# A change to a kernel

A Trainium2 kernel in raw Bass. Each change is traced through the code before it is run; then its result is given, and at the end why.

## The inputs

From the reference program:

~~~python
kernel_name = 'mk_adaln_ffn_d1_seqx_r8_67c5cd'
~~~

The reference program's inputs, by name, type and shape:

~~~text
x: float32 [64, 32, 512]
cond_512: float32 [64, 64]
L0_cond_weights: float32 [4, 32, 32, 3]
L0_cond_biases: float32 [4, 32]
L0_cond_mod_w: float32 [4, 32, 64]
L0_cond_mod_b: float32 [4, 32]
L0_ffn_lora_A: float32 [8, 16, 512]
L0_ffn_lora_B: float32 [8, 512, 16]
L0_ffn_W: float32 [512, 512]
L0_ffn_bias: float32 [512]
L0_ffn_lora_weights: float32 [8]
~~~

## The kernel

This version passes the check below. Parts that the changes do not touch are left out, as marked.

~~~python
from contextlib import ExitStack
import numpy as np
import concourse.bass as bass
from concourse import mybir
F32 = mybir.dt.float32
F32R = mybir.dt.float32r
ALU = mybir.AluOpType
ACT = mybir.ActivationFunctionType
B, C, L = 64, 32, 512
LAYERS, K, STYLE = 4, 3, 64
RANKS = 128
P = 128
POS = P // C
J = L // POS
OCT = 8
QUAD = 4
NOCT = B // OCT
HALVES = OCT // QUAD
TAPS = 6
SCALE = 1.0 / float(np.sqrt(C * K ** 2))
LORA_SCALE = 32 / 16
EPS = 1e-8
SPLIT = [(1, 0), (0, 1), (0, 0)]
BLUR = [1 / 8, 3 / 8, 3 / 8, 1 / 8]
W0T, W2T, W1F, W0F, W1T, W2F, W3F = range(7)
def build(nc, wpack, style, cols, lora_a, lora_b, wt, bias, x_blocks, x_edges, x_rows, out):
    ctx = ExitStack()
    with ctx:
        def sb(name, shape, dtype=F32):
            return ctx.enter_context(nc.sbuf_tensor(name, shape, dtype))
        def pair(name, shape):
            return [sb(f"{name}_hi", shape, F32R), sb(f"{name}_lo", shape, F32R)]
        def pb(name, shape):
            return ctx.enter_context(nc.psum_tensor(name, shape, F32))
        def sem(name):
            return ctx.enter_context(nc.semaphore(name))
        w_sb = sb("w_sb", [P, 7, K * C])
        style_sb = sb("style_sb", [STYLE, LAYERS * P + B])
        cols_sb = sb("cols_sb", [P, 9])
        lora_a_sb = sb("lora_a_sb", [P, J, POS])
# ... lines 41 to 48 left out
        blur3r = sb("blur3r", [P, TAPS * C])
        s0t = sb("s0t", [P, 8 * C])
# ... lines 51 to 55 left out
        s0f = sb("s0f", [P, 12 * C])
        s2f = sb("s2f", [P, 12 * C])
        s1f = sb("s1f", [P, 16 * C])
        s3f = sb("s3f", [P, 10 * C])
        w3_taps = sb("w3_taps", [P, 2, C])
        sty = sb("sty", [P, LAYERS, B])
        sty2 = sb("sty2", [P, LAYERS, B])
        root = sb("root", [P, LAYERS, B])
        root01 = sb("root01", [P, B])
        dem1 = sb("dem1", [P, B])
        dem2 = sb("dem2", [P, B])
        dem3 = sb("dem3", [P, B])
        eps_col = sb("eps_col", [P, 1])
        act_warm = sb("act_warm", [P, 1])
        wsq = sb("wsq", [C, LAYERS, K, POS, C])
        sc_t = sb("sc_t", [P, B])
        sc_v = sb("sc_v", [P, B])
        sc_y0 = sb("sc_y0", [P, B])
        bs_y0 = sb("bs_y0", [P, B])
        bs_v = sb("bs_v", [P, B])
        bs_t = sb("bs_t", [P, B])
        bs_end = sb("bs_end", [P, B])
        out_scale = sb("out_scale", [P, B // QUAD])
        out_const = sb("out_const", [P, B // QUAD])
# ... lines 80 to 82 left out
        full_y0 = sb("full_y0", [P, 2, OCT, C])
# ... lines 84 to 90 left out
        e_t = sb("e_t", [P, 8, B])
# ... lines 92 to 105 left out
        ones = sb("ones", [P, P])
        ps_y = [pb(f"ps_y{h}", [P, L]) for h in range(HALVES)]
        ps_z = [pb(f"ps_z{h}", [P, L]) for h in range(HALVES)]
        ps_av = pb("ps_av", [P, L])
        ps_ay0 = pb("ps_ay0", [P, L])
        ps_h = pb("ps_h", [P, L])
        ps_h4 = pb("ps_h4", [P, L])
        LORA_BANK = [ps_h, ps_h4, ps_y[1], ps_y[0]]
        e_dram = nc.dram_tensor("edge_rows", [2, 2 * POS, B, C], F32, kind="Internal").ap()
        ld_style = sem("ld_style")
        ld_cols = sem("ld_cols")
        ld_w = sem("ld_w")
        ld_xe = sem("ld_xe")
        ld_wt = sem("ld_wt")
# ... lines 120 to 129 left out
        strip_t = sem("strip_t")
        strip_s1t = sem("strip_s1t")
        split_high = sem("split_high")
        split_low = sem("split_low")
        strip_f = sem("strip_f")
# ... lines 135 to 137 left out
        demod_in = sem("demod_in")
        squared = sem("squared")
# ... lines 140 to 144 left out
        dem_mm = sem("dem_mm")
        rooted = sem("rooted")
        lora_mm = sem("lora_mm")
        lora_added = sem("lora_added")
# ... lines 149 to 155 left out
        edge_mm = sem("edge_mm")
        e_stage = sem("e_stage")
# ... lines 158 to 163 left out
        at_ready = sem("at_ready")
# ... lines 165 to 169 left out
        ay0_full = sem("ay0_full")
# ... lines 171 to 185 left out
        block = ctx.enter_context(nc.Block())
        def window(strip, first, n=POS):
            return strip[:, first * C:(first + n) * C]
        def over_c(t, n=C):
            return t.unsqueeze(2).broadcast_to([P, OCT, n])
        def every_other(t, q, k0):
            return t[q, :].rearrange("c (k o) -> c k o", o=C)[:, k0:min(k0 + 5, TAPS):2, :]
        def repeated(kind):
            return w_sb[0:C, kind, :].rearrange("c (k o) -> c k o", o=C).unsqueeze(2).broadcast_to([C, K, POS, C])
        @block.sync
        def _(sp):
            sp.dma_start(style_sb[:, :], style).then_inc(ld_style, 16)
            sp.dma_start(w_sb[:, :, :].rearrange("p k f -> p (k f)"), wpack).then_inc(ld_w, 16)
            sp.dma_start(x_edge[:, :, :], x_edges).then_inc(ld_xe, 16)
            sp.dma_start(w_eff[:, :, :].rearrange("p q o -> p (q o)"), wt).then_inc(ld_wt, 16)
            sp.wait_ge(zeroed, 1)
            for h in range(HALVES):
                sp.dma_start(x_half[h][:, :, 1:1 + J], x_blocks[:, h * QUAD:(h + 1) * QUAD, :]).then_inc(ld_x[h], 16)
            for h in range(HALVES):
                sp.dma_start(r_half[h][:, :], x_rows[h * P:(h + 1) * P, :]).then_inc(ld_r[h], 16)
            def shift_taps(n):
                sp.wait_ge(h_ready, n + 1)
                sp.dma_start(taps[C:P, :, 1, :, :], taps[0:P - C, :, 0, :, :]).then_inc(taps_in, 16)
                sp.dma_start(taps[0:3 * C, 1:3, 3, :, :], taps[C:P, 0:2, 0, :, :]).then_inc(taps_in, 16)
            shift_taps(0)
            sp.wait_ge(e_rows, 1)
            for side in range(2):
                sp.dma_start(e_dram[side].rearrange("k b c -> b k c"),
                             e_out[side * B:(side + 1) * B, :, :].bitcast(F32)
                             .rearrange("b a (q c) -> b (a q) c", q=POS)).then_inc(edge_written, 16)
            def octet(i, last):
                for h in range(HALVES):
                    sp.wait_ge(y_low[h], i + 1)
                    sp.dma_start(y_half[h][0:P:P - 1, :, :, :, :].bitcast(F32).rearrange("s a q b c -> s (a q) (b c)"),
                                 e_dram[:, :, bass.ds(i * OCT + h * QUAD, QUAD), :].rearrange("s k b c -> s k (b c)")
                                 ).then_inc(ends_in[h], 16)
                    if not last:
                        sp.wait_ge(conv_mm[h], i + 1)
                        sp.dma_start(x_half[h][:, :, 1:1 + J],
                                     x_blocks[:, bass.ds((i + 1) * OCT + h * QUAD, QUAD), :]).then_inc(ld_x[h], 16)
                if not last:
                    shift_taps(i + 1)
                for h in range(HALVES):
                    sp.wait_ge(o_ready[h], i + 1)
                    sp.dma_start(out[bass.ds((i * HALVES + h) * P, P), :], o_half[h][:, :]).then_inc(stored[h], 16)
                    if not last:
                        sp.dma_start(r_half[h][:, :],
                                     x_rows[bass.ds(((i + 1) * HALVES + h) * P, P), :]).then_inc(ld_r[h], 16)
            sp.wait_ge(edge_written, 32)
            with sp.Fori(0, NOCT - 1) as i:
                octet(i, False)
            octet(NOCT - 1, True)
            for h in range(HALVES):
                sp.wait_ge(stored[h], 16 * NOCT)
        @block.gpsimd
        def _(pool):
# ... lines 242 to 250 left out
            def low_strip(k):
                full, (high, low) = strips[k]
                pool.wait_ge(split_high, k + 1)
                nc.gpsimd.tensor_tensor(low[:, :], full[:, :], high[:, :].bitcast(F32),
                                        ALU.subtract).then_inc(split_low, 1)
                pool.wait_ge(split_low, k + 1)
            pool.wait_ge(zeroed, 1)
            pool.wait_ge(ld_w, 16)
            def place(strip, kind):
                for p in range(POS):
                    q = slice(p * C, (p + 1) * C)
                    nc.gpsimd.tensor_copy(strip[q, p * C:(p + K) * C], w_sb[q, kind, :]).then_inc(strip_t, 1)
            place(s2t, W2T)
            pool.wait_ge(strip_t, POS)
            pool.wait_ge(ld_xe, 16)
            pool.wait_ge(sty_ready, 1)
            nc.gpsimd.tensor_tensor(e_x[:, :, :], x_edge[:, :, :], sty[:, 0:1, :].broadcast_to([P, 4, B]),
                                    ALU.mult).then_inc(e_in, 1)
            pool.wait_ge(e_in, 1)
            place(s0t, W0T)
            pool.wait_ge(strip_t, 2 * POS)
            for k in range(2):
                nc.gpsimd.tensor_scalar(w1_blur[:, k, :], w_sb[:, W1F, :], 2.0 * BLUR[k], None,
                                        ALU.mult).then_inc(blur1_step, 1)
            pool.wait_ge(blur1_step, 2)
            for j in range(len(BLUR)):
# ... lines 277 to 291 left out
            for q in range(POS):
# ... lines 293 to 295 left out
                pool.wait_ge(w_low, q + 1)
            pool.wait_ge(lora_added, POS)
            for k in range(2):
                nc.gpsimd.tensor_tensor(w_part[:, k, :], w_eff[:, 2 * k, :], w_eff[:, 2 * k + 1, :],
# ... lines 300 to 304 left out
            def octet(i):
                for h in range(HALVES):
                    pool.wait_ge(ld_r[h], 16 * (i + 1))
                    nc.gpsimd.tensor_tensor(r_half[h][:, :], r_half[h][:, :], bias_sb[:, :],
                                            ALU.add).then_inc(r_biased[h], 1)
                    pool.wait_ge(r_biased[h], i + 1)
# ... lines 311 to 313 left out
        def _(act):
            act.dma_start(cols_sb[:, :], cols).then_inc(ld_cols, 16)
            act.dma_start(lora_b_sb[:, :], lora_b).then_inc(ld_lora_b, 16)
            act.dma_start(lora_a_sb[:, :, :].rearrange("r j q -> r (j q)"), lora_a).then_inc(ld_lora_a, 16)
            act.dma_start(bias_sb[:, :], bias.broadcast_to([P, L])).then_inc(ld_bias, 16)
            act.wait_ge(zeroed, 1)
            nc.scalar.activation(act_warm[:, :], eps_col[:, :], ACT.Sqrt)
            act.wait_ge(ld_cols, 16)
            nc.scalar.mul(coef[:, :], cols_sb[:, 8:9], LORA_SCALE).then_inc(coef_ready, 1)
            act.wait_ge(coef_ready, 1)
            act.wait_ge(ld_lora_b, 16)
            nc.scalar.activation(lora_bc[:, :], lora_b_sb[:, :], ACT.Copy, scale=coef[:, 0:1]).then_inc(lora_ready, 1)
            def place(strip, at, src, n):
                for p in range(POS):
                    q = slice(p * C, (p + 1) * C)
                    nc.scalar.activation(strip[q, at(p) * C:(at(p) + n) * C].rearrange("c (k o) -> c k o", o=C),
                                         src(p, q), ACT.Copy).then_inc(strip_f, 1)
            def shift_taps(n):
                act.wait_ge(h_ready, n + 1)
                for q, rows, src, blocks in ((2, slice(64, P), slice(0, 64), slice(0, 3)),
                                             (2, slice(0, 64), slice(64, P), slice(1, 3)),
                                             (3, slice(96, P), slice(0, 32), slice(0, 3)),
                                             (1, slice(0, 32), slice(96, P), slice(1, 3))):
                    before = slice(blocks.start - 1, blocks.stop - 1) if blocks.start else blocks
                    nc.scalar.activation(taps[rows, blocks, q, :, :].rearrange("p g b c -> p g (b c)"),
                                         taps[src, before, 0, :, :].rearrange("p g b c -> p g (b c)"),
                                         ACT.Copy).then_inc(taps_moved, 1)
            def high(full, parts, full_sem, high_sem, n):
                act.wait_ge(full_sem, n + 1)
                nc.scalar.activation(parts[0][:, :, :, :], full[:, :, :, :], ACT.Copy).then_inc(high_sem, 1)
            def high_w(q):
                act.wait_ge(lora_added, q + 1)
                nc.scalar.activation(w_pair[0][:, q, :], w_eff[:, q, :], ACT.Copy).then_inc(w_high, 1)
            act.wait_ge(ld_w, 16)
            place(s0f, lambda p: p + 3, lambda p, q: w_sb[q, W0F, :].rearrange("c (k o) -> c k o", o=C), K)
            act.wait_ge(dem_mm, 1)
            nc.scalar.activation(root[:, 2, :], ps_av[:, 2 * B:3 * B], ACT.Sqrt, bias=eps_col[:, :]).then_inc(rooted, 1)
            act.wait_ge(blur3_ready, 1)
            for p in range(POS):
                q = slice(p * C, (p + 1) * C)
                nc.scalar.activation(w3_taps[q, :, :],
                                     blur3r[q, :].rearrange("c (k o) -> c k o", o=C)[:, 3 - p:6 - p:2, :],
                                     ACT.Copy).then_inc(w3_ready, 1)
            for l, kind in ((3, W3F), (0, W0F), (1, W1T)):
                nc.scalar.activation(wsq[:, l, :, :, :], repeated(kind), ACT.Square).then_inc(squared, 1)
            act.wait_ge(dem_mm, 2)
            nc.scalar.activation(root[:, 0:2, :].rearrange("p l b -> p (l b)"), ps_z[1][:, 0:2 * B],
                                 ACT.Sqrt, bias=eps_col[:, :])
            nc.scalar.activation(root[:, 3, :], ps_z[1][:, 3 * B:4 * B], ACT.Sqrt,
                                 bias=eps_col[:, :]).then_inc(rooted, 1)
            act.wait_ge(blur1r_ready, 1)
            for p in range(POS):
                q = slice(p * C, (p + 1) * C)
                first = {0: -2, 1: -1, 2: -1, 3: 0}[p]
                nc.scalar.activation(s1t[q, (first + 4) * C:(first + 7) * C].rearrange("c (k o) -> c k o", o=C),
                                     every_other(blur1r, q, 4 - p + 2 * first), ACT.Copy).then_inc(strip_s1t, 1)
            act.wait_ge(blur1_step, 2 + len(BLUR))
            place(s1f, lambda p: 2 * p + 2, lambda p, q: blur1[q, :].rearrange("c (k o) -> c k o", o=C), TAPS)
            act.wait_ge(strip_t, POS)
            nc.scalar.activation(s2t_pair[0][:, :], s2t[:, :], ACT.Copy).then_inc(split_high, 1)
            place(s2f, lambda p: p + 3, lambda p, q: w_sb[q, W2F, :].rearrange("c (k o) -> c k o", o=C), K)
            act.wait_ge(strip_t, 2 * POS)
            nc.scalar.activation(s0t_pair[0][:, :], s0t[:, :], ACT.Copy).then_inc(split_high, 1)
            act.wait_ge(strip_s1t, POS)
            nc.scalar.activation(s1t_pair[0][:, :], s1t[:, :], ACT.Copy).then_inc(split_high, 1)
            place(s3f, lambda p: p // 2 + 3, lambda p, q: every_other(blur3r, q, 3 - p + 2 * (p // 2 - 1)), 3)
# ... lines 380 to 385 left out
            high(full_v, a_v, av_full, av_high, 1)
            def octet(i, walk=True, start=True):
                first = isinstance(i, int) and i == 0
                for h in range(HALVES):
                    if h == 0 and walk and not first:
                        high(full_v, a_v, av_full, av_high, i + 1)
                    act.wait_ge(conv_mm[h], i + 1)
                    if not first:
                        act.wait_ge(z_mm[h], i)
                    nc.scalar.activation(y_half[h][:, 0, :, :, :].rearrange("j q b c -> j b q c"),
                                         ps_y[h][:, :].rearrange("j (b q c) -> j b q c", b=QUAD, q=POS),
# ... lines 397 to 409 left out
        def _(dve):
            done = [0]
            def link(ins):
                done[0] += 1
                ins.then_inc(ve, 1)
                dve.wait_ge(ve, done[0])
            V = nc.vector
            dve.wait_ge(ld_w, 16)
            w2 = repeated(W2F)
            V.tensor_tensor(wsq[:, 2, :, :, :], w2, w2, ALU.mult).then_inc(demod_in, 1)
            dve.wait_ge(sty_mm, 1)
            dve.wait_ge(ld_cols, 16)
            for l in range(LAYERS):
                last = V.tensor_scalar(sty[:, l, :], ps_z[0][:, l * B:(l + 1) * B], cols_sb[:, l:l + 1], SCALE,
                                       ALU.add, ALU.mult)
            last.then_inc(sty_ready, 1)
            dve.wait_ge(sty_ready, 1)
            V.tensor_tensor(sty2[:, :, :], sty[:, :, :], sty[:, :, :], ALU.mult).then_inc(demod_in, 1)
            def blur(j, *kernels, signal=None):
                for dst, kind, gain in kernels:
                    part = dst[:, j * C:(j + K) * C]
                    last = V.scalar_tensor_tensor(part, w_sb[:, kind, :], gain * BLUR[j], part, ALU.mult, ALU.add)
                if signal is None:
                    link(last)
                else:
                    last.then_inc(signal, 1)
            dve.wait_ge(zeroed, 1)
            blur(0, (blur3r, W3F, 1.0))
            V.tensor_scalar(bs_end[:, :], sty[:, 2, :], cols_sb[:, 5:6], -2.0 * BLUR[0], ALU.mult, ALU.mult)
            blur(1, (blur3r, W3F, 1.0))
            V.tensor_scalar(bs_v[:, :], sty[:, 2, :], cols_sb[:, 5:6], 2.0, ALU.mult, ALU.mult)
            blur(2, (blur3r, W3F, 1.0))
            V.tensor_scalar(bs_t[:, :], sty[:, 3, :], cols_sb[:, 6:7], None, ALU.mult)
            blur(3, (blur3r, W3F, 1.0), signal=blur3_ready)
            V.tensor_tensor(sc_v[:, :], sty[:, 2, :], sty[:, 1, :], ALU.mult)
            dve.wait_ge(rooted, 1)
            link(V.reciprocal(dem2[:, :], root[:, 2, :]))
            link(V.tensor_tensor(sc_t[:, :], sty[:, 3, :], dem2[:, :], ALU.mult))
            def start_taps(col):
                for slot in range(2):
                    last = V.tensor_tensor(full_t[:, slot, :, :],
                                           w3_taps[:, slot, :].unsqueeze(1).broadcast_to([P, OCT, C]),
                                           over_c(sc_t[:, col]), ALU.mult)
                last.then_inc(at_full, 1)
            def low(full, parts, high_sem, ready, n):
                dve.wait_ge(high_sem, n)
                V.tensor_tensor(parts[1][:, :, :, :], full[:, :, :, :], parts[0][:, :, :, :].bitcast(F32),
                                ALU.subtract).then_inc(ready, 1)
            dve.wait_ge(w3_ready, POS)
            start_taps(slice(0, OCT))
            blur(0, (blur1r, W1T, 2.0))
            dve.wait_ge(rooted, 2)
            V.tensor_tensor(root01[:, :], root[:, 0, :], root[:, 1, :], ALU.mult)
            blur(1, (blur1r, W1T, 2.0))
            blur(2, (blur1r, W1T, 2.0))
            blur(3, (blur1r, W1T, 2.0), signal=blur1r_ready)
            def scale_av(col):
                V.tensor_tensor(full_v[:, :, :, :], ps_av[:, :].rearrange("p (s b c) -> p s b c", s=2, b=OCT),
                                sc_v[:, col].unsqueeze(1).unsqueeze(3).broadcast_to([P, 2, OCT, C]),
                                ALU.mult).then_inc(av_full, 1)
            def scale_ay0(col):
                V.tensor_tensor(full_y0[:, :, :, :], ps_ay0[:, :].rearrange("p (s b c) -> p s b c", s=2, b=OCT),
                                sc_y0[:, col].unsqueeze(1).unsqueeze(3).broadcast_to([P, 2, OCT, C]),
                                ALU.mult).then_inc(ay0_full, 1)
            def scale_h(col):
                V.tensor_tensor(taps[:, 0:2, 0, :, :], ps_h[:, :].rearrange("p (s b c) -> p s b c", s=2, b=OCT),
                                sty[:, 0, col].unsqueeze(1).unsqueeze(3).broadcast_to([P, 2, OCT, C]), ALU.mult)
                V.tensor_tensor(taps[0:C, 2, 0, :, :], ps_h4[0:C, 0:OCT * C].rearrange("p (b c) -> p b c", b=OCT),
                                sty[0:C, 0, col].unsqueeze(2).broadcast_to([C, OCT, C]),
                                ALU.mult).then_inc(h_ready, 1)
            def add_lora(q):
                dve.wait_ge(lora_mm, q + 1)
                dve.wait_ge(ld_wt, 16)
                V.tensor_tensor(w_eff[:, q, :], w_eff[:, q, :], LORA_BANK[q][:, :], ALU.add).then_inc(lora_added, 1)
            dve.wait_ge(av_mm, 1)
            scale_av(slice(0, OCT))
            V.reciprocal(dem1[:, :], root[:, 1, :])
            link(V.reciprocal(sc_y0[:, :], root01[:, :]))
            link(V.tensor_scalar(bs_y0[:, :], dem1[:, :], cols_sb[:, 4:5], None, ALU.mult))
            V.tensor_copy(e_y0[:, 0:7:3, :], bs_y0[:, :].unsqueeze(1).broadcast_to([P, 3, B]))
            dve.wait_ge(edge_mm, 1)
            two = [P, 2, B]
            y0_left, y0_right = e_y0[:, 2:6:3, :], e_y0[:, 1:5:3, :]
            for k, dst in ((0, y0_left), (1, y0_right)):
                last = V.tensor_tensor(dst, ps_y[0][:, 2 * k * B:2 * (k + 1) * B].rearrange("p (k b) -> p k b", b=B),
                                       sc_y0[:, :].unsqueeze(1).broadcast_to(two), ALU.mult)
            link(last)
            for dst in (y0_left, y0_right):
                last = V.tensor_tensor(dst, dst, bs_y0[:, :].unsqueeze(1).broadcast_to(two), ALU.add)
            last.then_inc(e_stage, 1)
            add_lora(0)
            dve.wait_ge(ay0_mm, 1)
            scale_ay0(slice(0, OCT))
            add_lora(1)
            add_lora(2)
            def end_stage(dst, src, scale, shift):
                eight = [P, 8, B]
                link(V.tensor_tensor(dst[:, :, :], src[:, :].rearrange("p (k b) -> p k b", b=B),
                                     scale[:, :].unsqueeze(1).broadcast_to(eight), ALU.mult))
                return V.tensor_tensor(dst[:, :, :], dst[:, :, :], shift[:, :].unsqueeze(1).broadcast_to(eight),
                                       ALU.add)
            dve.wait_ge(edge_mm, 2)
            link(end_stage(e_v, ps_z[0], sc_v, bs_v))
            V.tensor_tensor(e_v[0:C, 0, :], e_v[0:C, 0, :], bs_end[0:C, :], ALU.add)
            V.tensor_tensor(e_v[P - C:P, 7, :], e_v[P - C:P, 7, :], bs_end[P - C:P, :],
                            ALU.add).then_inc(e_stage, 1)
            dve.wait_ge(h_mm, 1)
            dve.wait_ge(taps_zeroed, 1)
            scale_h(slice(0, OCT))
            start_taps(slice(OCT, 2 * OCT))
            add_lora(3)
            dve.wait_ge(edge_mm, 3)
            end_stage(e_t, ps_z[1], sc_t, bs_t).then_inc(e_stage, 1)
            low(full_t, a_t, at_high, at_ready, 1)
            V.reciprocal(dem3[:, :], root[:, 3, :])
            dve.wait_ge(edge_mm, 4)
            link(V.tensor_copy(e_const[:, :], ps_z[0][:, B:2 * B]))
            V.tensor_tensor(e_diff[:, :, :], ps_z[0][:, 0:3 * B].rearrange("p (k b) -> p k b", b=B)[:, 0:3:2, :],
                            e_const[:, :].unsqueeze(1).broadcast_to(two), ALU.subtract).then_inc(e_stage, 1)
            link(V.tensor_tensor(const_rep[:, :], e_const[:, :], dem3[:, :], ALU.mult))
            dve.wait_ge(av_mm, 2)
            scale_av(slice(OCT, 2 * OCT))
            low(full_v, a_v, av_high, av_ready, 1)
            dve.wait_ge(turned_mm, 1)
            link(V.tensor_copy(e_out[:, 0, :], ps_z[1][:, 0:P]))
            V.tensor_tensor(e_out[:, 1, :], ps_z[1][:, 0:P], e_out[:, 0, :].bitcast(F32),
                            ALU.subtract).then_inc(e_rows, 1)
            for r in range(QUAD):
# ... lines 538 to 541 left out
            def copy_w_total():
                dve.wait_ge(wtot_mm, 1)
                V.tensor_copy(w_total[:, :], ps_z[0][:, :]).then_inc(wtot_copied, 1)
                dve.wait_ge(wtot_copied, 1)
            def octet(i, walk=True, start=True):
                def col(n):
                    return slice(n * OCT, (n + 1) * OCT) if isinstance(n, int) else bass.ds(n * OCT, OCT)
                def row(t, h):
                    return t[:, bass.ds(i * HALVES + h, 1)]
                def add_const(h):
                    dve.wait_ge(r_biased[h], i + 1)
                    V.scalar_tensor_tensor(r_half[h][:, :], w_total[:, :], row(out_const, h), r_half[h][:, :],
                                           ALU.mult, ALU.add).then_inc(r_const[h], 1)
                def y_low_part(h):
                    dve.wait_ge(y_high[h], i + 1)
                    V.tensor_tensor(y_half[h][:, 1, :, :, :].rearrange("j q b c -> j b q c"),
                                    ps_y[h][:, :].rearrange("j (b q c) -> j b q c", b=QUAD, q=POS),
                                    y_half[h][:, 0, :, :, :].bitcast(F32).rearrange("j q b c -> j b q c"),
                                    ALU.subtract).then_inc(y_low[h], 1)
# ... lines 561 to 580 left out
                for h in range(HALVES):
# ... lines 582 to 585 left out
                    V.scalar_tensor_tensor(o_half[h][:, :], ps_z[h][:, :], row(out_scale, h), r_half[h][:, :],
                                           ALU.mult, ALU.add).then_inc(o_ready[h], 1)
                    if start and h == 0:
                        low(full_t, a_t, at_high, at_ready, i + 2)
# ... lines 590 to 595 left out
        def _(pe):
            mm = nc.tensor.matmul
            def keep_warm(n):
                for _ in range(n):
                    mm(ps_ay0[:, :], warm[:, 0:P], warm[:, :], start=True, stop=True)
            pe.wait_ge(warm_ready, 1)
            keep_warm(5)
            pe.wait_ge(ld_style, 16)
            for l in range(LAYERS):
                last = mm(ps_z[0][:, l * B:(l + 1) * B], style_sb[:, l * P:(l + 1) * P],
                          style_sb[:, LAYERS * P:], start=True, stop=True)
            last.then_inc(sty_mm, 1)
            def lora(q):
                mm(LORA_BANK[q][:, :], lora_a_sb[:, :, q], lora_bc[:, :],
                   start=True, stop=True).then_inc(lora_mm, 1)
            keep_warm(7)
            pe.wait_ge(demod_in, 2)
            def sum_squares(dst, l):
                for k in range(K):
                    last = mm(dst[:, l * B:(l + 1) * B], wsq[:, l, k, :, :].rearrange("i r o -> i (r o)"),
                              sty2[0:C, l, :], start=(k == 0), stop=(k == K - 1))
                return last
            sum_squares(ps_av, 2).then_inc(dem_mm, 1)
            pe.wait_ge(lora_ready, 1)
            pe.wait_ge(ld_lora_a, 16)
            lora(0)
            def walk(dst, *terms):
                passes = [(strip[pw], first, state[pm], slot) for strip, first, state, slot in terms
                          for pw, pm in (SPLIT if len(strip) == 2 else [(0, 0)])]
                for k, (strip, first, state, slot) in enumerate(passes):
                    last = mm(dst, window(strip, first), state[:, slot, :, :].rearrange("p b c -> p (b c)"),
                              start=(k == 0), stop=(k == len(passes) - 1))
                return last
            one, two = slice(0, OCT * C), slice(OCT * C, 2 * OCT * C)
            def walk_t_to_v(s2t_pair=s2t_pair, a_t=a_t):
                walk(ps_av[:, one], (s2t_pair, 0, a_t, 1))
                walk(ps_av[:, two], (s2t_pair, 2, a_t, 0)).then_inc(av_mm, 1)
            def walk_v_to_y0(s1t_pair=s1t_pair, a_v=a_v):
                walk(ps_ay0[:, one], (s1t_pair, 2, a_v, 0), (s1t_pair, 0, a_v, 1))
                walk(ps_ay0[:, two], (s1t_pair, 6, a_v, 0), (s1t_pair, 4, a_v, 1)).then_inc(ay0_mm, 1)
            def walk_y0_to_x(s0t_pair=s0t_pair, a_y0=a_y0):
                walk(ps_h4[:, one], (s0t_pair, 4, a_y0, 1))
                walk(ps_h[:, one], (s0t_pair, 0, a_y0, 0))
                walk(ps_h[:, two], (s0t_pair, 4, a_y0, 0), (s0t_pair, 0, a_y0, 1)).then_inc(h_mm, 1)
            def accumulate(*terms):
                for k, (dst, w, m) in enumerate(terms):
                    last = mm(dst, w, m, start=(k == 0), stop=(k == len(terms) - 1))
                return last
            def blocks(t, first, n, step=1):
                return t[:, first:first + (n - 1) * step + 1:step, :]
            def banked(ps, first, n, step=1):
                return blocks(ps[:, :].rearrange("p (k b) -> p k b", b=B), first, n, step)
            pe.wait_ge(strip_t, POS)
            pe.wait_ge(at_full, 1)
            walk_t_to_v([s2t], [full_t])
            for n, l in enumerate((3, 0, 1)):
                pe.wait_ge(squared, n + 1)
                last = sum_squares(ps_z[1], l)
            last.then_inc(dem_mm, 1)
            pe.wait_ge(strip_f, POS)
            pe.wait_ge(e_in, 1)
            p0 = ps_y[0]
            accumulate((banked(p0, 0, 4), window(s0f, 4), blocks(e_x, 0, 4)),
                       (banked(p0, 0, 2, 2), window(s0f, 0), blocks(e_x, 1, 2, 2)),
                       (banked(p0, 1, 2, 2), window(s0f, 8), blocks(e_x, 0, 2, 2))).then_inc(edge_mm, 1)
            lora(1)
            pe.wait_ge(av_full, 1)
            pe.wait_ge(strip_s1t, POS)
            walk_v_to_y0([s1t], [full_v])
            pe.wait_ge(e_stage, 1)
            pe.wait_ge(strip_f, 2 * POS)
            p1 = ps_z[0]
            accumulate((banked(p1, 0, 4), window(s1f, 4), blocks(e_y0, 2, 4)),
                       (banked(p1, 1, 3), window(s1f, 12), blocks(e_y0, 0, 3)))
            accumulate((banked(p1, 4, 4), window(s1f, 8), blocks(e_y0, 1, 4)),
                       (banked(p1, 4, 3), window(s1f, 0), blocks(e_y0, 4, 3))).then_inc(edge_mm, 1)
            lora(2)
            pe.wait_ge(ay0_full, 1)
            pe.wait_ge(lora_added, 2)
            walk_y0_to_x([s0t], [full_y0])
            pe.wait_ge(e_stage, 2)
            pe.wait_ge(strip_f, 3 * POS)
            p2 = ps_z[1]
            accumulate((banked(p2, 0, 8), window(s2f, 4), blocks(e_v, 0, 8)),
                       (banked(p2, 0, 3), window(s2f, 0), blocks(e_v, 5, 3)),
                       (banked(p2, 5, 3), window(s2f, 8), blocks(e_v, 0, 3)),
                       (banked(p2, 4, 2), window(s2f, 0), blocks(e_v, 2, 2)),
                       (banked(p2, 2, 2), window(s2f, 8), blocks(e_v, 4, 2)),
                       (banked(p2, 6, 1), window(s2f, 0), blocks(e_v, 1, 1)),
                       (banked(p2, 1, 1), window(s2f, 8), blocks(e_v, 6, 1)),
                       ).then_inc(edge_mm, 1)
            lora(3)
            pe.wait_ge(e_stage, 3)
            pe.wait_ge(strip_f, 4 * POS)
            accumulate(
                       (banked(p1, 0, 3), window(s3f, 4), blocks(e_t, 0, 3)),
                       (banked(p1, 0, 3), window(s3f, 2), blocks(e_t, 5, 3)),
                       (banked(p1, 0, 1), window(s3f, 0), blocks(e_t, 3, 1)),
                       (banked(p1, 1, 1), window(s3f, 0), blocks(e_t, 1, 1)),
                       (banked(p1, 2, 1), window(s3f, 6), blocks(e_t, 4, 1)),
                       (banked(p1, 1, 1), window(s3f, 6), blocks(e_t, 6, 1)),
                       ).then_inc(edge_mm, 1)
            pe.wait_ge(split_low, 3)
            pe.wait_ge(at_ready, 1)
            walk_t_to_v()
            def turn_ends():
                pe.wait_ge(e_stage, 4)
                pe.wait_ge(ident_ready, 1)
                nc.tensor.transpose(ps_z[1][:, 0:P], e_diff[:, :, :].rearrange("p s b -> p (s b)"),
                                    ident[:, :]).then_inc(turned_mm, 1)
            def sum_w():
                pe.wait_ge(wfold_ready, 1)
                mm(ps_z[0][:, :], ones[:, :], w_fold[:, :], start=True, stop=True).then_inc(wtot_mm, 1)
            def convolve(h):
                for b in range(QUAD):
                    s = h * QUAD + b
                    for g in range(3):
                        last = mm(ps_y[h][:, b * P:(b + 1) * P], x_half[h][:, b, g:g + J],
                                  taps[:, g, :, s, :], start=(g == 0), stop=(g == 2))
                last.then_inc(conv_mm[h], 1)
            def feed_forward(h):
                for q in range(POS):
                    for k, (py, pw) in enumerate(SPLIT):
                        last = mm(ps_z[h][:, :], y_half[h][:, py, q, :, :].rearrange("j b c -> j (b c)"),
                                  w_pair[pw][:, q, :], start=(q == 0 and k == 0), stop=(q == POS - 1 and k == 2))
                last.then_inc(z_mm[h], 1)
            def octet(i, last_octet):
                first_octet = isinstance(i, int) and i == 0
                if not last_octet and not first_octet:
                    pe.wait_ge(at_ready, i + 1)
                    walk_t_to_v()
                pe.wait_ge(ld_x[0], 16 * (i + 1))
                pe.wait_ge(taps_in, 32 * (i + 1))
                pe.wait_ge(taps_moved, 4 * (i + 1))
                if first_octet:
                    pe.wait_ge(lora_added, POS)
                convolve(0)
                if first_octet:
                    turn_ends()
                if not last_octet:
                    pe.wait_ge(av_ready, i + 1)
                    walk_v_to_y0()
                pe.wait_ge(ld_x[1], 16 * (i + 1))
                convolve(1)
                if first_octet:
                    sum_w()
                if not last_octet:
                    pe.wait_ge(ay0_ready, i + 1)
                    walk_y0_to_x()
                for h in range(HALVES):
                    pe.wait_ge(ends_in[h], 16 * (i + 1))
# ... lines 747 to 753 left out
            with pe.Fori(1, NOCT - 1) as i:
                octet(i, False)
            octet(NOCT - 1, True)
_OUT = (B, C, L)
def kernel(**inputs):
    import concourse.bacc as bacc
    from concourse.bass_utils import run_bass_kernel_spmd
    a = {k: np.asarray(v) for k, v in inputs.items()}
    w = a["L0_cond_weights"]
    rev = w[:, :, :, ::-1]
    kinds = [w[0].transpose(0, 2, 1), w[2].transpose(0, 2, 1), w[1].transpose(0, 2, 1),
             rev[0].transpose(1, 2, 0), rev[1].transpose(1, 2, 0), rev[2].transpose(1, 2, 0),
             rev[3].transpose(1, 2, 0)]
    wpack = np.tile(np.stack(kinds, 1).reshape(C, 7 * K * C), (POS, 1))
    mod = a["L0_cond_mod_w"].transpose(2, 0, 1)
    mod = np.broadcast_to(mod[:, :, None, :], (STYLE, LAYERS, POS, C)).reshape(STYLE, LAYERS * P)
    style = np.concatenate([mod, a["cond_512"].T], 1)
    lw = np.broadcast_to(a["L0_ffn_lora_weights"][:, None], (8, 16)).reshape(P, 1)
    cols = np.concatenate([np.tile(a["L0_cond_mod_b"].T, (POS, 1)), np.tile(a["L0_cond_biases"].T, (POS, 1)), lw], 1)
    x = a["x"]
    blocks = x.reshape(B, C, J, POS).transpose(3, 1, 0, 2).reshape(P, B, J)
    arrays = {
        "wpack": wpack, "style": style, "cols": cols,
# ... lines 777 to 786 left out
    args = [nc.dram_tensor(k, v.shape, F32, kind="ExternalInput").ap() for k, v in arrays.items()]
    res = nc.dram_tensor("out", (B * C, L), F32, kind="ExternalOutput").ap()
# ... lines 789 to 792 left out
~~~

## The check

Each version is built for the chip and then run in the instruction-level simulator with its race detector on. The run must end, and the outputs must be finite and agree with the reference within bounds. A version can fail by a data race, a semaphore race, a deadlock, NaN or inf, wrong values, a read of memory that it has not written, or a refusal by the build. The simulator fills memory that was never written with NaN and refuses most reads of bytes that still belong to an earlier tile. The race detector takes semaphore waits and drains, with what follows from them, as order. Queue order serves between TensorE's matmuls and transposes, except in the row-tile case below; on another engine it does not order a compute instruction's write after an earlier compute instruction's read, whatever the distance. It also counts as data races, when nothing orders them, two engines on one PSUM bank and 32-partition quadrant, reads included; two matmuls from different row tiles of one tiling mode into one bank and quadrant; and two Pool instructions in which different Q7 cores both read or both write the same 16 partitions, the cores being counted from each operand's start partition. A wait on an engine's compute instruction covers its earlier compute instructions. Most reads of SBUF or PSUM bytes last written under another tensor's name are refused, padding included.

## Change 1, to the kernel above

~~~diff
--- before.py
+++ after.py
@@ -22,7 +22,7 @@
 EPS = 1e-8
 SPLIT = [(1, 0), (0, 1), (0, 0)]
 BLUR = [1 / 8, 3 / 8, 3 / 8, 1 / 8]
-W0T, W2T, W1F, W0F, W1T, W2F, W3F = range(7)
+W0T, W2T, W1F, W0F, W1T, W3F, W2F = range(7)
 def build(nc, wpack, style, cols, lora_a, lora_b, wt, bias, x_blocks, x_edges, x_rows, out):
     ctx = ExitStack()
     with ctx:
@@ -67,7 +67,7 @@
         dem3 = sb("dem3", [P, B])
         eps_col = sb("eps_col", [P, 1])
         act_warm = sb("act_warm", [P, 1])
-        wsq = sb("wsq", [C, LAYERS, K, POS, C])
+        wsq = sb("wsq", [K * C, LAYERS, POS, C])
         sc_t = sb("sc_t", [P, B])
         sc_v = sb("sc_v", [P, B])
         sc_y0 = sb("sc_y0", [P, B])
@@ -190,8 +190,10 @@
             return t.unsqueeze(2).broadcast_to([P, OCT, n])
         def every_other(t, q, k0):
             return t[q, :].rearrange("c (k o) -> c k o", o=C)[:, k0:min(k0 + 5, TAPS):2, :]
-        def repeated(kind):
-            return w_sb[0:C, kind, :].rearrange("c (k o) -> c k o", o=C).unsqueeze(2).broadcast_to([C, K, POS, C])
+        SQUARED = W0F, W1T, W3F, W2F
+        def tap_weights(k, first, n):
+            return (w_sb[k * C:(k + 1) * C, SQUARED[first]:SQUARED[first] + n, k * C:(k + 1) * C]
+                    .unsqueeze(2).broadcast_to([C, n, POS, C]))
         @block.sync
         def _(sp):
             sp.dma_start(style_sb[:, :], style).then_inc(ld_style, 16)
@@ -344,18 +346,22 @@
             def high_w(q):
                 act.wait_ge(lora_added, q + 1)
                 nc.scalar.activation(w_pair[0][:, q, :], w_eff[:, q, :], ACT.Copy).then_inc(w_high, 1)
-            act.wait_ge(ld_w, 16)
-            place(s0f, lambda p: p + 3, lambda p, q: w_sb[q, W0F, :].rearrange("c (k o) -> c k o", o=C), K)
+            def square(k):
+                nc.scalar.activation(wsq[k * C:(k + 1) * C, 0:3, :, :], tap_weights(k, 0, 3),
+                                     ACT.Square).then_inc(squared, 1)
             act.wait_ge(dem_mm, 1)
             nc.scalar.activation(root[:, 2, :], ps_av[:, 2 * B:3 * B], ACT.Sqrt, bias=eps_col[:, :]).then_inc(rooted, 1)
+            act.wait_ge(ld_w, 16)
+            square(0)
             act.wait_ge(blur3_ready, 1)
             for p in range(POS):
                 q = slice(p * C, (p + 1) * C)
                 nc.scalar.activation(w3_taps[q, :, :],
                                      blur3r[q, :].rearrange("c (k o) -> c k o", o=C)[:, 3 - p:6 - p:2, :],
                                      ACT.Copy).then_inc(w3_ready, 1)
-            for l, kind in ((3, W3F), (0, W0F), (1, W1T)):
-                nc.scalar.activation(wsq[:, l, :, :, :], repeated(kind), ACT.Square).then_inc(squared, 1)
+            square(1)
+            square(2)
+            place(s0f, lambda p: p + 3, lambda p, q: w_sb[q, W0F, :].rearrange("c (k o) -> c k o", o=C), K)
             act.wait_ge(dem_mm, 2)
             nc.scalar.activation(root[:, 0:2, :].rearrange("p l b -> p (l b)"), ps_z[1][:, 0:2 * B],
                                  ACT.Sqrt, bias=eps_col[:, :])
@@ -415,8 +421,10 @@
                 dve.wait_ge(ve, done[0])
             V = nc.vector
             dve.wait_ge(ld_w, 16)
-            w2 = repeated(W2F)
-            V.tensor_tensor(wsq[:, 2, :, :, :], w2, w2, ALU.mult).then_inc(demod_in, 1)
+            for k in range(K):
+                w2 = tap_weights(k, 3, 1)
+                last = V.tensor_tensor(wsq[k * C:(k + 1) * C, 3:4, :, :], w2, w2, ALU.mult)
+            last.then_inc(demod_in, 1)
             dve.wait_ge(sty_mm, 1)
             dve.wait_ge(ld_cols, 16)
             for l in range(LAYERS):
@@ -434,14 +442,9 @@
                 else:
                     last.then_inc(signal, 1)
             dve.wait_ge(zeroed, 1)
-            blur(0, (blur3r, W3F, 1.0))
-            V.tensor_scalar(bs_end[:, :], sty[:, 2, :], cols_sb[:, 5:6], -2.0 * BLUR[0], ALU.mult, ALU.mult)
-            blur(1, (blur3r, W3F, 1.0))
-            V.tensor_scalar(bs_v[:, :], sty[:, 2, :], cols_sb[:, 5:6], 2.0, ALU.mult, ALU.mult)
-            blur(2, (blur3r, W3F, 1.0))
-            V.tensor_scalar(bs_t[:, :], sty[:, 3, :], cols_sb[:, 6:7], None, ALU.mult)
+            for j in range(len(BLUR) - 1):
+                blur(j, (blur3r, W3F, 1.0))
             blur(3, (blur3r, W3F, 1.0), signal=blur3_ready)
-            V.tensor_tensor(sc_v[:, :], sty[:, 2, :], sty[:, 1, :], ALU.mult)
             dve.wait_ge(rooted, 1)
             link(V.reciprocal(dem2[:, :], root[:, 2, :]))
             link(V.tensor_tensor(sc_t[:, :], sty[:, 3, :], dem2[:, :], ALU.mult))
@@ -458,11 +461,13 @@
             dve.wait_ge(w3_ready, POS)
             start_taps(slice(0, OCT))
             blur(0, (blur1r, W1T, 2.0))
-            dve.wait_ge(rooted, 2)
-            V.tensor_tensor(root01[:, :], root[:, 0, :], root[:, 1, :], ALU.mult)
+            V.tensor_tensor(sc_v[:, :], sty[:, 2, :], sty[:, 1, :], ALU.mult)
             blur(1, (blur1r, W1T, 2.0))
+            V.tensor_scalar(bs_t[:, :], sty[:, 3, :], cols_sb[:, 6:7], None, ALU.mult)
             blur(2, (blur1r, W1T, 2.0))
+            V.tensor_scalar(bs_v[:, :], sty[:, 2, :], cols_sb[:, 5:6], 2.0, ALU.mult, ALU.mult)
             blur(3, (blur1r, W1T, 2.0), signal=blur1r_ready)
+            V.tensor_scalar(bs_end[:, :], sty[:, 2, :], cols_sb[:, 5:6], -2.0 * BLUR[0], ALU.mult, ALU.mult)
             def scale_av(col):
                 V.tensor_tensor(full_v[:, :, :, :], ps_av[:, :].rearrange("p (s b c) -> p s b c", s=2, b=OCT),
                                 sc_v[:, col].unsqueeze(1).unsqueeze(3).broadcast_to([P, 2, OCT, C]),
@@ -483,6 +488,8 @@
                 V.tensor_tensor(w_eff[:, q, :], w_eff[:, q, :], LORA_BANK[q][:, :], ALU.add).then_inc(lora_added, 1)
             dve.wait_ge(av_mm, 1)
             scale_av(slice(0, OCT))
+            dve.wait_ge(rooted, 2)
+            link(V.tensor_tensor(root01[:, :], root[:, 0, :], root[:, 1, :], ALU.mult))
             V.reciprocal(dem1[:, :], root[:, 1, :])
             link(V.reciprocal(sc_y0[:, :], root01[:, :]))
             link(V.tensor_scalar(bs_y0[:, :], dem1[:, :], cols_sb[:, 4:5], None, ALU.mult))
@@ -517,10 +524,10 @@
             dve.wait_ge(taps_zeroed, 1)
             scale_h(slice(0, OCT))
             start_taps(slice(OCT, 2 * OCT))
-            add_lora(3)
             dve.wait_ge(edge_mm, 3)
             end_stage(e_t, ps_z[1], sc_t, bs_t).then_inc(e_stage, 1)
             low(full_t, a_t, at_high, at_ready, 1)
+            add_lora(3)
             V.reciprocal(dem3[:, :], root[:, 3, :])
             dve.wait_ge(edge_mm, 4)
             link(V.tensor_copy(e_const[:, :], ps_z[0][:, B:2 * B]))
@@ -608,14 +615,12 @@
             def lora(q):
                 mm(LORA_BANK[q][:, :], lora_a_sb[:, :, q], lora_bc[:, :],
                    start=True, stop=True).then_inc(lora_mm, 1)
-            keep_warm(7)
+            keep_warm(3)
             pe.wait_ge(demod_in, 2)
-            def sum_squares(dst, l):
-                for k in range(K):
-                    last = mm(dst[:, l * B:(l + 1) * B], wsq[:, l, k, :, :].rearrange("i r o -> i (r o)"),
-                              sty2[0:C, l, :], start=(k == 0), stop=(k == K - 1))
-                return last
-            sum_squares(ps_av, 2).then_inc(dem_mm, 1)
+            def sum_squares(dst, l, at):
+                return mm(dst[:, l * B:(l + 1) * B], wsq[:, at, :, :].rearrange("i r o -> i (r o)"),
+                          sty2[0:K * C, l, :], start=True, stop=True)
+            sum_squares(ps_av, 2, 3).then_inc(dem_mm, 1)
             pe.wait_ge(lora_ready, 1)
             pe.wait_ge(ld_lora_a, 16)
             lora(0)
@@ -648,9 +653,9 @@
             pe.wait_ge(strip_t, POS)
             pe.wait_ge(at_full, 1)
             walk_t_to_v([s2t], [full_t])
-            for n, l in enumerate((3, 0, 1)):
-                pe.wait_ge(squared, n + 1)
-                last = sum_squares(ps_z[1], l)
+            pe.wait_ge(squared, K)
+            for at, l in enumerate((0, 1, 3)):
+                last = sum_squares(ps_z[1], l, at)
             last.then_inc(dem_mm, 1)
             pe.wait_ge(strip_f, POS)
             pe.wait_ge(e_in, 1)
@@ -658,10 +663,13 @@
             accumulate((banked(p0, 0, 4), window(s0f, 4), blocks(e_x, 0, 4)),
                        (banked(p0, 0, 2, 2), window(s0f, 0), blocks(e_x, 1, 2, 2)),
                        (banked(p0, 1, 2, 2), window(s0f, 8), blocks(e_x, 0, 2, 2))).then_inc(edge_mm, 1)
-            lora(1)
             pe.wait_ge(av_full, 1)
             pe.wait_ge(strip_s1t, POS)
             walk_v_to_y0([s1t], [full_v])
+            lora(1)
+            pe.wait_ge(ay0_full, 1)
+            pe.wait_ge(lora_added, 2)
+            walk_y0_to_x([s0t], [full_y0])
             pe.wait_ge(e_stage, 1)
             pe.wait_ge(strip_f, 2 * POS)
             p1 = ps_z[0]
@@ -670,9 +678,7 @@
             accumulate((banked(p1, 4, 4), window(s1f, 8), blocks(e_y0, 1, 4)),
                        (banked(p1, 4, 3), window(s1f, 0), blocks(e_y0, 4, 3))).then_inc(edge_mm, 1)
             lora(2)
-            pe.wait_ge(ay0_full, 1)
-            pe.wait_ge(lora_added, 2)
-            walk_y0_to_x([s0t], [full_y0])
+            lora(3)
             pe.wait_ge(e_stage, 2)
             pe.wait_ge(strip_f, 3 * POS)
             p2 = ps_z[1]
@@ -684,20 +690,17 @@
                        (banked(p2, 6, 1), window(s2f, 0), blocks(e_v, 1, 1)),
                        (banked(p2, 1, 1), window(s2f, 8), blocks(e_v, 6, 1)),
                        ).then_inc(edge_mm, 1)
-            lora(3)
-            pe.wait_ge(e_stage, 3)
-            pe.wait_ge(strip_f, 4 * POS)
-            accumulate(
-                       (banked(p1, 0, 3), window(s3f, 4), blocks(e_t, 0, 3)),
-                       (banked(p1, 0, 3), window(s3f, 2), blocks(e_t, 5, 3)),
-                       (banked(p1, 0, 1), window(s3f, 0), blocks(e_t, 3, 1)),
-                       (banked(p1, 1, 1), window(s3f, 0), blocks(e_t, 1, 1)),
-                       (banked(p1, 2, 1), window(s3f, 6), blocks(e_t, 4, 1)),
-                       (banked(p1, 1, 1), window(s3f, 6), blocks(e_t, 6, 1)),
-                       ).then_inc(edge_mm, 1)
-            pe.wait_ge(split_low, 3)
-            pe.wait_ge(at_ready, 1)
-            walk_t_to_v()
+            def end_stage_3():
+                pe.wait_ge(e_stage, 3)
+                pe.wait_ge(strip_f, 4 * POS)
+                accumulate(
+                           (banked(p1, 0, 3), window(s3f, 4), blocks(e_t, 0, 3)),
+                           (banked(p1, 0, 3), window(s3f, 2), blocks(e_t, 5, 3)),
+                           (banked(p1, 0, 1), window(s3f, 0), blocks(e_t, 3, 1)),
+                           (banked(p1, 1, 1), window(s3f, 0), blocks(e_t, 1, 1)),
+                           (banked(p1, 2, 1), window(s3f, 6), blocks(e_t, 4, 1)),
+                           (banked(p1, 1, 1), window(s3f, 6), blocks(e_t, 6, 1)),
+                           ).then_inc(edge_mm, 1)
             def turn_ends():
                 pe.wait_ge(e_stage, 4)
                 pe.wait_ge(ident_ready, 1)
@@ -731,6 +734,10 @@
                     pe.wait_ge(lora_added, POS)
                 convolve(0)
                 if first_octet:
+                    end_stage_3()
+                    pe.wait_ge(split_low, 3)
+                    pe.wait_ge(at_ready, 1)
+                    walk_t_to_v()
                     turn_ends()
                 if not last_octet:
                     pe.wait_ge(av_ready, i + 1)
@@ -762,8 +769,8 @@
     w = a["L0_cond_weights"]
     rev = w[:, :, :, ::-1]
     kinds = [w[0].transpose(0, 2, 1), w[2].transpose(0, 2, 1), w[1].transpose(0, 2, 1),
-             rev[0].transpose(1, 2, 0), rev[1].transpose(1, 2, 0), rev[2].transpose(1, 2, 0),
-             rev[3].transpose(1, 2, 0)]
+             rev[0].transpose(1, 2, 0), rev[1].transpose(1, 2, 0), rev[3].transpose(1, 2, 0),
+             rev[2].transpose(1, 2, 0)]
     wpack = np.tile(np.stack(kinds, 1).reshape(C, 7 * K * C), (POS, 1))
     mod = a["L0_cond_mod_w"].transpose(2, 0, 1)
     mod = np.broadcast_to(mod[:, :, None, :], (STYLE, LAYERS, POS, C)).reshape(STYLE, LAYERS * P)
~~~

### Trace

1. Hunks in order.
- Kinds renumbered: W3F=5, W2F=6. `wsq` becomes [96, 4, 4, 32], and `tap_weights` replaces `repeated`.
- ACT: `place(s0f)` moves behind the squares. `square(0..2)` increments `squared`, and `ld_w` is waited on after `rooted` 1.
- DVE: three small products fill `wsq[.., 3:4]`. `bs_*` and `sc_v` move into the blur1r chain, and `root01` moves behind `scale_av`. `add_lora(3)` moves behind `low(full_t, ...)`.
- PE: `keep_warm(3)`, and one matmul per layer in `sum_squares`. `lora(1)` moves behind `walk_v_to_y0`. The first `walk_y0_to_x([s0t], [full_y0])` moves ahead of the waits on `e_stage` 1 and `strip_f` 8. `lora(3)` moves earlier. `end_stage_3` and the second `walk_t_to_v` move behind the first `convolve(0)`.
- Host: `rev[3]` and `rev[2]` swap in `kinds`.

2. Kinds and squares. SQUARED = (3, 4, 5, 6), so `tap_weights(k, 0, 3)` takes kinds 3..5 = W0F, W1T, W3F, and `tap_weights(k, 3, 1)` takes kind 6 = W2F. The host stacks rev[0], rev[1], rev[3], rev[2] there, which agrees. For k=0, 1, 2 the partitions are 0:32, 32:64, 64:96 and the columns 0:32, 32:64, 64:96. `wpack` is tiled over four partition groups, so group k holds tap k of the same weights. The shape [32, n, 1, 32] broadcasts to [32, n, 4, 32]. This closes.

3. `sum_squares`. The contraction has 96 rows: `wsq[:, at]` against `sty2[0:96, l, :]`, whose rows repeat the 32 channels because `mod` is broadcast over POS. The sum over 96 rows equals the former three 32-row matmuls. `enumerate((0, 1, 3))` gives at=0→l=0, 1→1, 2→3, and at=3→l=2 is explicit. All agree with SQUARED. Output columns 0..63, 64..127 and 192..255 of `ps_z[1]` are separate finished groups, so clearing the bank's bits at each start loses nothing. The wait `squared, K` is 3 and there are three increments. DVE's last increment of `demod_in` covers its earlier two products. This closes.

4. ACT order. `rooted` 1 needs `dem_mm` 1, which needs `demod_in` 2, from DVE alone. `w3_ready` still follows `blur3_ready`. `squared` 3 and `strip_f` 4 then follow without any PE wait in between. The root reads wait for `dem_mm` 2, which needs `squared` 3, issued earlier on ACT. No cycle.

5. DVE scratch values. Is `sc_v` complete before `scale_av`? It is issued before `blur(1, (blur1r...))`, whose `link` waits on a later DVE instruction, so it is covered. `bs_t` is covered by the link of blur(2). `bs_v` and `bs_end` have no link right behind them, but `link(V.tensor_tensor(root01...))` comes before their use in `end_stage` and in the adds on `e_v` behind it. `root01` is linked before `reciprocal(sc_y0, root01)`, and `dem1` is covered by the link on `sc_y0`. The wait on `rooted` 2 precedes both root reads. This closes.

6. LoRA banks. `lora(1)` writes `ps_h4`, whose DVE read gives `lora_added` 2, waited on before the walk overwrites `ps_h` and `ps_h4`. `lora(3)` writes `ps_y[0]`, where the stage-0 edge result lay. `pe.wait_ge(e_stage, 1)` stands before it, and DVE read that bank before `e_stage` 1. `convolve(0)` then waits for `lora_added` 4. This closes.

7. Deadlock through the late `end_stage_3`? `convolve(0)` needs `lora_added` 4. DVE reaches `add_lora(3)` after `edge_mm` 3, which PE gives before the octet, and after `at_high`. Only then does DVE wait for `edge_mm` 4, which PE gives after `convolve(0)`. On these engines there is no cycle. The ACT lines giving `at_high`, `w_high` and `taps_moved` are left out (380 to 385). If a `high_w(3)` stood before the `full_t` copy, DVE and ACT would block each other. That stays unknown.

8. The moved `walk_y0_to_x`. Its stationary operand is `window(s0t, ...)`. Who writes `s0t`, and which PE wait covers it? Pool writes it with `place(s0t, W0T)`: four `tensor_copy` instructions taking `strip_t` from 4 to 8. Pool follows with `pool.wait_ge(strip_t, 2 * POS)`, then the `w1_blur` products and the blur1 chain.
PE's only wait on that semaphore in this stretch is `pe.wait_ge(strip_t, POS)`, value 4, which covers s2t.
Before the change, the walk stood behind `pe.wait_ge(strip_f, 2 * POS)`. `strip_f` 5..8 come from `place(s1f, ...)`, behind `act.wait_ge(blur1_step, 2 + len(BLUR))`, and Pool's `blur1_step` increments follow `strip_t` 8. That chain ordered `s0t` before the read.

9. Does another chain remain? PE's waits from `at_full` 1 up to the new position, each traced back:
- `at_full` 1: DVE, behind `w3_ready` and `rooted` 1; no late Pool event.
- `squared` 3: ACT, behind `dem_mm` 1, `ld_w` and `blur3_ready`.
- `strip_f` 4: ACT's s0f, from `w_sb`.
- `e_in` 1: Pool, but before `place(s0t)` in program order.
- `av_full` 1: DVE, behind `av_mm` 1 and the blurs.
- `strip_s1t` 4: ACT, behind `blur1r_ready`; the wait on `blur1_step` comes after it on ACT.
- `ay0_full` 1 and `lora_added` 2: DVE, behind `rooted` 2, `edge_mm` 1, `lora_mm`, `ld_wt` and `ay0_mm`. None leads to `strip_t` above 4.
`strip_t` 8 is waited on by ACT for the split copy, after `strip_s1t` and `place(s1f)`, too late for these chains. Nothing printed orders Pool's four copies into `s0t` before PE's reads. The left-out Pool lines before `place` only precede it, and left-out lines after it have no signal among the waits just listed.

10. Is it a real overlap of bytes? `place` fills columns p*32 to (p+3)*32 on partition group p, while the walk reads windows 0:128 and 128:256 of all 128 partitions. They overlap. The engines have separate instruction streams that only semaphores order, as the Trainium skill's architecture overview says. Even if Pool finishes earlier in time, the detector counts only waits and drains and what follows from them.

11. Remaining banks. `end_stage_3` rewrites `ps_z[0]` behind `e_stage` 3, after DVE's e_v read. `turn_ends` writes `ps_z[1]` behind `e_stage` 4, after the e_t read. The second `walk_t_to_v` rewrites `ps_av`, whose earlier read is covered by `av_full` 1. `sum_w` comes behind `turn_ends`, after e_diff was read. These close.

12. Weighing. The unordered read of `s0t` by PE against Pool's `place(s0t, W0T)` holds on every schedule, and is met in the preamble, before the octets. The `at_high` deadlock rests only on unseen lines. The forecast is a data race on `s0t`.

Verdict before the run: it fails with a data race (chance of passing: 6 in 100).

### Result

The version failed with a data race.

~~~text
RaceCondition: Single-core race (core 0)
READ(s0t) without proper synchronization with prior op WRITE(s0t) which is Pool instruction #28, but this READ is only synchronized with Pool instructions through #25.
Prior Instruction I-192 :  PL TensorCopy out=[dt.float32@s0t_set+16448:[[256, 32], [1, 96]]] in=[dt.float32@w_sb_set+43008:[[672, 32], [1, 96]]]  update:S[strip_t]++1
Current Instruction I-702 :  PE Matmult wait:S[lora_added]>=2 out=[dt.float32@ps_h4_set:[[512, 128], [1, 256]]] in=[dt.float32@full_y0_set+256:[[512, 128], [1, 256]], dt.float32@s0t_set+128:[[256, 128], [1, 128]]] start_tensor_calc=True stop_tensor_calc=True tile_size=(128, 128) tile_position=(0, 0) 
~~~

## Trying a fix

Steps 8 and 9 already found this fault. The message's I-702 is the first matmul of `walk_y0_to_x([s0t], [full_y0])`, writing `ps_h4`. It is ordered through Pool #25 only, while I-192, which fills part of `s0t`, is Pool #28. The repair supplies a PE wait for `strip_t` 8.

~~~diff
--- before.py
+++ after.py
@@ -670,4 +670,5 @@
             pe.wait_ge(ay0_full, 1)
             pe.wait_ge(lora_added, 2)
+            pe.wait_ge(strip_t, 2 * POS)
             walk_y0_to_x([s0t], [full_y0])
             pe.wait_ge(e_stage, 1)
~~~

`strip_t` reaches 8 only when all four copies of `place(s0t, W0T)` have completed, so every read of `s0t` follows them. Before those copies Pool waits for `ld_xe` and `sty_ready`, which need nothing from PE after `sty_mm`, so the printed lines show no new cycle. The other early operands keep their own waits. The remaining risk is a second fault in the later octet code, above all the ACT order in the left-out lines around `add_lora(3)` and `at_high`. Chance of passing: 80 in 100.

The patched version passed the check.

The pass confirms that waiting for `strip_t` 8 orders the four `s0t` copies before the early walk, and that the feared cycle around `add_lora(3)` and `at_high` does not occur; the patched version was not run on a chip. The patch cures the fault and keeps the walk's new place. The wait holds that walk, and the PE instructions behind it, until Pool's four copies have completed.

## Why change 1 failed

The deciding rule is the one the check states: between these engines, only semaphore waits and drains, with what follows from them, count as order. The Trainium skill's architecture overview likewise says that the engines run in parallel and synchronize only through semaphores. Before the change, the walk's protection was indirect, through `strip_f` 5 to 8 and ACT's wait on `blur1_step`, a wait meant for another strip. A chip could read incomplete weights when Pool is late (not run).

The trace in hindsight. Steps 8 and 9 decided it: the lost `strip_f` chain, and the list of remaining waits, none reaching `strip_t` above 4. Both hold.

Step 7 left a doubt on omitted ACT lines: `high_w(3)` ahead of the `full_t` copy. The failing run does not test it. The patched version leaves that order alone and ran to the end, so the deadlock is absent there. Step 8's link from `blur1_step` is printed for its first two increments, which follow Pool's wait for `strip_t` 8; the later ones lie partly in left-out lines.

To carry over. When a matmul block is moved ahead of waits on one engine, trace each operand's writer through every wait left in front of it. A wait on another strip's semaphore may have been the only thing ordering that operand.
